# Count tables moved to a right-hand pool whose space layer 2's buffers take over in mid-layer, with the first two row ranges of h1 loaded and split early and one more heavy tile in layer 2

A Trainium2 kernel in Tile, reviewed for correctness before it was run.

## The reference

~~~python
import numpy as np
import jax
import jax.numpy as jnp
def _softmax(x, axis=-1):
    return jax.nn.softmax(x, axis=axis)
def _gelu(x):
    return jax.nn.gelu(x, approximate=True)
def _silu(x):
    return jax.nn.silu(x)
def _sigmoid(x):
    return jax.nn.sigmoid(x)
def _layernorm(x, axis=-1, eps=1e-05):
    m = jnp.mean(x, axis=axis, keepdims=True)
    v = jnp.var(x, axis=axis, keepdims=True)
    return (x - m) / jnp.sqrt(v + eps)
def _scatter_add(tgt, idx, src, axis=0):
    return tgt.at[idx].add(src)
def _segment_sum(src, seg, n):
    return jax.ops.segment_sum(src, seg, n)
kernel_name = 'mk_gnn_resnorm_d1_gnn_r8_f15b8b'
def setup_inputs(seed: int=0):
    np.random.seed(seed)
    _w = jnp.asarray
    def _rec_inputs():
        import jax
        import jax.numpy as jnp
        _gk = jax.random.key(seed)
        x = -0.0002117 + 1 * jax.random.normal(jax.random.fold_in(_gk, 1), (6250, 256), jnp.float32)
        src = jax.random.randint(jax.random.fold_in(_gk, 2), (100000,), 0, 6250, jnp.int32)
        dst = jnp.minimum((6250 * jax.random.uniform(jax.random.fold_in(_gk, 3), (100000,)) ** 2.0).astype(jnp.int32), 49999)
        _o = jnp.argsort(dst, stable=True)
        src = src[_o]
        dst = dst[_o]
        return (x, src, dst)
    x, src, dst = _rec_inputs()
    def _L0_gnn_setup():
        import jax, jax.numpy as jnp
        import numpy as np
        N_NODES = 12500
        N_EDGES = 200000
        NFEAT, NHID, NCLASS = (256, 512, 256)
        def _init_params(key):
            ks = jax.random.split(key, 8)
            s = 0.02
            p = {'W1a': jax.random.normal(ks[0], (NFEAT, NHID), jnp.float32) * s, 'b1a': jnp.zeros((NHID,), jnp.float32), 'W1b': jax.random.normal(ks[1], (NHID, NHID), jnp.float32) * s, 'b1b': jnp.zeros((NHID,), jnp.float32), 'W2a': jax.random.normal(ks[2], (NHID, NHID), jnp.float32) * s, 'b2a': jnp.zeros((NHID,), jnp.float32), 'W2b': jax.random.normal(ks[3], (NHID, NCLASS), jnp.float32) * s, 'b2b': jnp.zeros((NCLASS,), jnp.float32), 'eps1': jnp.zeros((), jnp.float32), 'eps2': jnp.zeros((), jnp.float32)}
            return p
        def _gin_agg(h, src, dst, eps, n_nodes):
            agg = jax.ops.segment_sum(h[src], dst, num_segments=n_nodes)
            return (1.0 + eps) * h + agg
        key = jax.random.key(seed)
        kx, ke, kp = jax.random.split(key, 3)
        x = jax.random.normal(kx, (N_NODES, NFEAT), jnp.float32)
        edge_index = jax.random.randint(ke, (2, N_EDGES), 0, N_NODES, jnp.int64)
        inp = {'x': x, 'edge_index': edge_index}
        inp.update(_init_params(kp))
        return inp
    _L0_gnn_all = _L0_gnn_setup()
    _L0_gnn_in = {k: v for k, v in _L0_gnn_all.items() if k in ('W1a', 'b1a', 'W1b', 'b1b', 'W2a', 'b2a', 'W2b', 'b2b', 'eps1', 'eps2')}
    del _L0_gnn_all
    return {'x': x, 'src': src, 'dst': dst, 'L0_gnn_W1a': _L0_gnn_in['W1a'], 'L0_gnn_b1a': _L0_gnn_in['b1a'], 'L0_gnn_W1b': _L0_gnn_in['W1b'], 'L0_gnn_b1b': _L0_gnn_in['b1b'], 'L0_gnn_W2a': _L0_gnn_in['W2a'], 'L0_gnn_b2a': _L0_gnn_in['b2a'], 'L0_gnn_W2b': _L0_gnn_in['W2b'], 'L0_gnn_b2b': _L0_gnn_in['b2b'], 'L0_gnn_eps1': _L0_gnn_in['eps1'], 'L0_gnn_eps2': _L0_gnn_in['eps2']}
def reference(x, src, dst, L0_gnn_W1a, L0_gnn_b1a, L0_gnn_W1b, L0_gnn_b1b, L0_gnn_W2a, L0_gnn_b2a, L0_gnn_W2b, L0_gnn_b2b, L0_gnn_eps1, L0_gnn_eps2):
    import jax
    import jax.numpy as jnp
    def _L0_gnn_ref(x, edge_index, W1a, b1a, W1b, b1b, W2a, b2a, W2b, b2b, eps1, eps2):
        import jax, jax.numpy as jnp
        import numpy as np
        N_NODES = 12500
        N_EDGES = 200000
        NFEAT, NHID, NCLASS = (256, 512, 256)
        def _init_params(key):
            ks = jax.random.split(key, 8)
            s = 0.02
            p = {'W1a': jax.random.normal(ks[0], (NFEAT, NHID), jnp.float32) * s, 'b1a': jnp.zeros((NHID,), jnp.float32), 'W1b': jax.random.normal(ks[1], (NHID, NHID), jnp.float32) * s, 'b1b': jnp.zeros((NHID,), jnp.float32), 'W2a': jax.random.normal(ks[2], (NHID, NHID), jnp.float32) * s, 'b2a': jnp.zeros((NHID,), jnp.float32), 'W2b': jax.random.normal(ks[3], (NHID, NCLASS), jnp.float32) * s, 'b2b': jnp.zeros((NCLASS,), jnp.float32), 'eps1': jnp.zeros((), jnp.float32), 'eps2': jnp.zeros((), jnp.float32)}
            return p
        def _gin_agg(h, src, dst, eps, n_nodes):
            agg = jax.ops.segment_sum(h[src], dst, num_segments=n_nodes)
            return (1.0 + eps) * h + agg
        src, dst = (edge_index[0], edge_index[1])
        n = x.shape[0]
        h = _gin_agg(x, src, dst, eps1, n)
        h = jax.nn.relu(h @ W1a + b1a)
        h = jax.nn.relu(h @ W1b + b1b)
        h = _gin_agg(h, src, dst, eps2, n)
        h = jax.nn.relu(h @ W2a + b2a)
        out = h @ W2b + b2b
        return out
    edge_index = jnp.stack([src, dst])
    x = _layernorm(x + _L0_gnn_ref(x, edge_index, L0_gnn_W1a, L0_gnn_b1a, L0_gnn_W1b, L0_gnn_b1b, L0_gnn_W2a, L0_gnn_b2a, L0_gnn_W2b, L0_gnn_b2b, L0_gnn_eps1, L0_gnn_eps2), axis=-1)
    return x
~~~

## The kernel before

This version passed the check below.

Parts that the change does not touch are left out, as marked.

~~~python
import heapq
import math
from contextlib import ExitStack
import concourse.bass as bass
import concourse.tile as tile
from concourse import mybir
from concourse.masks import make_identity
from concourse._compat import with_exitstack
F32 = mybir.dt.float32
I32 = mybir.dt.int32
F32R = mybir.dt.float32r
AF = mybir.ActivationFunctionType
ALU = mybir.AluOpType
AX = mybir.AxisListType
P = 128
EPS_LN = 1e-5
GRP = 20
PARTS = 4
SLOTS = 32
BURST = 4
PIECES = 6
THIRDS = 3
EARLY = 2
HEAVY = (9, 7)
BAND = 16
W = 11
WHOLE = 10
NARROW = 4
RANGE = 4
PAIR = 2
PASSED = (2, 4, 3)
BATCH = 4
PACES = (1.15, 1.4)
STEP = 0.6
ADD = 0.5
AHEAD = 4
ACCS = (6, 8)
LAG = 10
LEAST = 4
BLOCKS = 2
BANKS = 8
BANK = 512
SPREAD = 3.0
SPLITS = 2
TILES = 2
SIGMAS = 5.0
FEWER = 4.0
EXACT = 32
PASS = 0.00042
PRODUCT = 0.000475
SYNC = mybir.DependencyInfo(mybir.DependencyClass.Sync, mybir.DependencyReason.DATA)
NACC = 4
GGRP = 6
BLK = 512
def deviation(e, E):
    return SIGMAS * math.sqrt(max(e, 1) * max(1.0 - e / E, 0.0)) + 24
def span(N, E, e, n, sigmas, extra=0):
    per = E * E / (2.0 * N * e)
    root = (sigmas + math.sqrt(sigmas * sigmas + 4 * n)) / 2
    return root * root / per + 1 + extra
def counted(N, E, tiles):
    def node(e):
        return N * min((e + deviation(e, E)) / E, 1.0) ** 2
# ... lines 64 to 87 left out
    return total, taken
def steps(N, E, taken, tiles):
    def reached(c):
        return N * min((c * P + deviation(c * P, E)) / E, 1.0) ** 2
# ... lines 92 to 111 left out
def places(N, E, c, chunks):
    def node(e, side):
        return N * min(max((e + side * deviation(e, E)) / E, 0.0), 1.0) ** 2
    groups, lo, hi = [], [], []
# ... lines 116 to 141 left out
NEXT = (0.03, 0.0)
LINK = {"PE": 0.4, "DVE": 0.2, "ACT": 0.3}
GATHERS = (1.28, 1.265)
LANDINGS = (14.0, 10.0)
LOAD = 6.0
LANDED = 2.5
SUMS = 0.00172
TURN = 0.1
JOIN = (1, 3)
SIDE = 3
MERGE = 0.1
SOWN = 60.0
FETCH = (10.0, 60.0)
PACED = 2.0
LINK_IN = 1.20
SPACED = 6.0
BEGAN = 4.5
ENDING = 3
BEGINS = (0.0, -40.0)
FREES = (20.0, -4.0)
FILL = (0.2, 0.2)
FILLED = ((500.0, 2000.0), (-4.0, 30.0), (580.0, 2000.0))
def dve(n):
    return 0.085 + 0.00105 * n
def act(n):
    return 0.12 + 0.00083 * n
class Event:
    def __init__(self, plan):
        self.plan, self.done, self.waiting = plan, False, []
    def set(self):
        self.done = True
        for w in self.waiting:
            self.plan.at(self.plan.now, self.plan.step, w)
        self.waiting = []
class Count(Event):
    def __init__(self, plan):
        super().__init__(plan)
        self.done, self.n = True, 0
    def more(self, n=1):
        self.n += n
        self.done = not self.n
    def less(self):
        self.plan.then(self.one)
    def one(self):
# ... lines 186 to 188 left out
class Token:
    def __init__(self, room, number):
        self.room, self.number, self.users, self.over = room, number, 1, False
        self.tile = room.make() if room.make else None
    def release(self):
        self.room.plan.then(self.room.back, self)
    def used(self):
# ... lines 196 to 198 left out
class Room:
    make = None
    def __init__(self, plan, size, turns=True):
        self.plan, self.size, self.turns = plan, size, turns
        self.given, self.waiting, self.left = [], [], list(range(size))
    def free(self):
        if not self.turns:
            return bool(self.left)
        return len(self.given) < self.size or self.given[-self.size].over
    def take(self):
        if not self.turns:
            return Token(self, self.left.pop(0))
# ... lines 211 to 213 left out
    def back(self, token):
# ... lines 215 to 217 left out
        while self.waiting and self.free():
            first = min(self.waiting)
            self.waiting.remove(first)
            self.plan.step(first[2], self.take())
class Plan:
    def __init__(self, now, free, between):
        self.now = self.ending = now
        self.between = between
# ... lines 226 to 228 left out
        for e, t in free.items():
            self.at(t, self.grant, e)
    def at(self, t, what, *args):
        self.count += 1
        heapq.heappush(self.events, (t, self.count, what, args))
    def then(self, what, *args):
        self.at(self.ending, what, *args)
    def start(self, process):
# ... lines 237 to 243 left out
    def step(self, process, given=None):
        self.ending = self.now
        self.take(process, self.advance(process, given))
    def take(self, process, ask):
        while ask:
            kind = ask[0]
# ... lines 250 to 258 left out
            elif kind == "get":
                self.count += 1
                ask[1].waiting.append((ask[2], self.count, process))
                return
            elif kind == "rest":
# ... lines 264 to 302 left out
):
    nc = tc.nc
    N, D = x.shape
    E = src.shape[0]
    H = w1a.shape[1]
    KD, KH = D // P, H // P
    NT = -(-N // P)
    NCH = -(-E // P)
    NC, taken = counted(N, E, HEAVY[0])
    STEPS, END, PASSES = steps(N, E, taken, HEAVY[0])
    LOW, HIGH = bounds(N, E, STEPS, END)
    FINE = STEPS[END[1]][0]
    BASE, UNDER = LOW[FINE], W - 1
# ... lines 316 to 319 left out
    NG = len(groups)
    BEGIN = (next(g for g in range(NG) if groups[g][0] == NC), 0)
    SAME = HEAVY[0] == HEAVY[1]
    assert SAME or lo[BEGIN[0]] >= HEAVY[1]
    NCP = groups[-1][0] + PARTS * groups[-1][1]
# ... lines 325 to 330 left out
    KM = max(h - l for l, h in zip(lo, hi)) + 1
    PAD = N
    ROWS = -(-(N + 1 + P) // P) * P
    const = ctx.enter_context(tc.tile_pool(name="const", bufs=1))
    dram = ctx.enter_context(tc.tile_pool(name="dram", bufs=1, space=bass.MemoryType.DRAM))
    h1 = dram.tile([N, H], F32, name="h1")
    order = ctx.enter_context(ExitStack())
    order.enter_context(tc.manual_schedule())
    srcs = const.tile([P, NCP], I32, name="srcs")
    slot = const.tile([P, NCP], mybir.dt.float16, name="slot")
    low = const.tile([P, NC], mybir.dt.float16, name="low")
    spot = const.tile([P, NC], F32, name="spot")
    dst_turned = dram.tile([P, NCP], F32, name="dst_turned")
# ... lines 344 to 346 left out
    COLUMNS = -(-NT * W // 4) * 4
    ident = const.tile([P, P], F32, name="ident")
    make_identity(nc, ident)
    nc.gpsimd.memset(srcs[:, full:], 0)
    iota = const.tile([P, P], F32, name="iota")
    nc.gpsimd.iota(iota, pattern=[[1, P]], base=0, channel_multiplier=0,
                   allow_small_or_imprecise_dtypes=True)
    part = const.tile([P, 1], F32, name="part")
    nc.gpsimd.iota(part, pattern=[[0, 1]], base=0, channel_multiplier=1,
                   allow_small_or_imprecise_dtypes=True)
    parti = const.tile([P, 1], I32, name="parti")
    part32 = const.tile([P, 1], F32, name="part32")
    numbers = const.tile([P, COLUMNS], mybir.dt.float16, name="numbers")
# ... lines 360 to 373 left out
    early = const.tile([P, PIECES * BURST * D], F32, name="early")
    gathered = {}
    last_sum = {}
    def gather(number, i, table, width, *places):
        if i >= len(pieces[number]):
            return
# ... lines 380 to 392 left out
    def together(first, others):
        for o in others:
            tc.add_manual_dep(first.ins, o.ins.name, SYNC, reason="together")
    assert KD * H == KH * D
    wide_w = const.tile([P, KH, H], F32, name="wide_w")
    narrow_w = const.tile([P, KD * H], F32, name="narrow_w")
    w1a_s, w1b_s = narrow_w.rearrange("p (k f) -> p k f", k=KD), wide_w
    w2a_s, w2b_s = wide_w, narrow_w.rearrange("p (k f) -> p k f", k=KH)
    b2b_s = const.tile([P, D], F32, name="b2b_s")
    mask = const.tile([P, KM, NG], F32, name="mask")
    home = const.tile([P, NG], F32, name="home")
    flag = const.tile([1, 1], I32, name="flag")
    start = const.tile([1, NC], I32, name="start")
    zero = const.tile([P, 1], F32, name="zero")
    b1b_s = const.tile([P, H], F32, name="b1b_s")
    eyes = const.tile([P, 2, P], F32R, name="eyes")
    e1 = const.tile([P, 2], F32, name="e1")
    b1a_s = const.tile([P, KH], F32, name="b1a_s")
    b2a_s = const.tile([P, KH], F32, name="b2a_s")
    lneps = const.tile([P, 1], F32, name="lneps")
    wide_of = const.tile([P, NC], mybir.dt.float16, name="wide_of")
    near, lowest = spot, mask[:, 1, :]
    headi, basei = home.bitcast(I32), mask[:, 0, :].bitcast(I32)
    with tc.tile_pool(name="prep", bufs=1) as prep, tc.tile_pool(
        name="prepp", bufs=1, space=bass.MemoryType.PSUM
    ) as prepp:
        dstf = prep.tile([P, NCP], F32, name="dstf")
# ... lines 420 to 422 left out
        HALF = THIRDS * P
# ... lines 424 to 427 left out
        def raw_tail(a, queue, name):
            raw = prep.tile([P, P], I32, name=name)
# ... lines 430 to 444 left out
        dst_raw = [
            prep.tile([P, THIRDS, P], I32, name=f"dst_raw{k}") for k in range(halves)
# ... lines 447 to 450 left out
        warm = prep.tile([P, 1], F32, name="warm")
# ... lines 452 to 454 left out
        first = prep.tile([P, P], F32, name="first")
        nc.vector.memset(first, 0.0)
        nc.vector.memset(first[0:1, :], 1.0)
        last = prep.tile([P, P], F32, name="last")
        nc.scalar.copy(last, ident[:, P - 1 : P].to_broadcast([P, P]))
        ones = prep.tile([P, 1], F16, name="ones")
# ... lines 461 to 479 left out
        highest = prep.tile([P, NC], F32, name="highest")
        least = prep.tile([P, NC], F32, name="least")
        upper = prep.tile([P, ng], F32, name="upper")
# ... lines 483 to 491 left out
        def turn(raw, m, tp, copy, name):
            rawf = prep.tile([P, P], F32, name=name)
            copy(rawf[:m], raw[:m])
            nc.tensor.transpose(tp[:, :m], rawf[:m, :], ident[:m, :m])
        def turn_half(raw, tp, copy, name):
            rawf = prep.tile([P, THIRDS, P], F32, name=name)
# ... lines 498 to 505 left out
        def bank_of():
            return prepp.tile([P, BANK], F32, tag="tp", name="tp", bufs=4)
# ... lines 508 to 512 left out
        src_raw = [
            prep.tile([P, THIRDS, P], I32, name=f"src_raw{k}") for k in range(halves)
# ... lines 515 to 530 left out
        src_f = [prep.tile([P, THIRDS, P], F32, name=f"src_rawf{k}") for k in range(halves)]
        assert NC <= nf and ng <= BANK
        cp = prepp.tile([P, NC], F32, name="cp")
# ... lines 534 to 552 left out
        sloti = prep.tile([P, NCP], I32, name="sloti")
        nc.scalar.copy(sloti, dstf)
        assert PARTS * NG <= BANK
        heads = prepp.tile([P, PARTS * NG], F32, name="heads")
# ... lines 557 to 569 left out
        def violated(do, width, *args, **kw):
            v = prep.tile([P, width], F16, name=f"viol{len(checks)}")
# ... lines 572 to 587 left out
        beyond = prep.tile([P, NCP - full], F32, name="beyond")
# ... lines 589 to 658 left out
        fp = prepp.tile([1, BANK], F32, name="fp")
# ... lines 660 to 671 left out
        fsum = prep.tile([1, 1], F32, name="fsum")
# ... lines 673 to 686 left out
    def second_weights():
        for to, of, n in ((w2a_s, w2a, 1), (w2b_s, w2b, 2)):
            of = of.rearrange("(k p) f -> p k f", p=P)
            for k in range(0, KH, n):
                nc.sync.dma_start(to[:, k : k + n, :], of[:, k : k + n, :])
                yield ("rest", SPACED)
    def rows(t):
        return min(P, N - t * P)
    def in_parts(engine, to, of):
        m = to.shape[0]
        cut = m // 16 * 16
        for a, b in ((0, cut), (cut, m)):
            if a < b:
                engine.dma_start(to[a:b], of[a:b])
    def halve(upper, lower, of):
        nc.scalar.copy(upper, of)
        nc.vector.tensor_tensor(lower, of, upper, op=ALU.subtract)
    def norm(pool, y, m, r):
        st = pool.tile([P, 6], F32, tag="st", name="st", bufs=3)
        nc.vector.bn_stats(st[:m], y[:m])
        mv = pool.tile([P, 2], F32, tag="mv", name="mv", bufs=3)
        nc.vector.bn_aggr(mv[:m], st[:m])
        sd = pool.tile([P, 1], F32, tag="sd", name="sd", bufs=3)
        nc.scalar.activation(sd[:m], mv[:m, 1:2], AF.Sqrt, bias=lneps[:m])
        rs = pool.tile([P, 1], F32, tag="rs", name="rs", bufs=3)
        nc.vector.reciprocal(rs[:m], sd[:m])
        o = pool.tile([P, D], F32, tag="o", name="o", bufs=3)
# ... lines 714 to 717 left out
    def ordered(ctx):
        odram = ctx.enter_context(
            tc.tile_pool(name="odram", bufs=1, space=bass.MemoryType.DRAM)
        )
        ctx.enter_context(tc.manual_schedule())
        line = iota
        ranges = [range(k, min(k + RANGE, NT)) for k in range(0, NT, RANGE)]
        spans = [range(k, min(k + PAIR, NT)) for k in range(0, NT, PAIR)]
        assert RANGE % PAIR == 0 and N // P % PAIR == 0
        U8, U16 = mybir.dt.uint8, mybir.dt.uint16
        kept = [range(1)] + [
            range(max(1, min(ts)), min(HEAVY[1], max(ts) + 1)) for ts in reversed(PASSES)
        ]
        kept = [ts for ts in kept if len(ts)]
        assert [t for ts in kept for t in ts] == list(range(HEAVY[1]))
        counts = [
            odram.tile([P, NT, len(ts) * P], U8 if ts[0] else U16, name=f"counts{ts[0]}")
            for ts in kept
        ]
        halves = odram.tile([N, 2 * D], F32, name="halves")
        def layer(number, ctx, table, width, scale, wa, ba, wb, bias, wide):
            tiles = HEAVY[number - 1]
            once = number == 1
            order = list(reversed(range(BEGIN[number - 1], NG)))
            kk = width // P
            late_ = not once
            keep = ctx.enter_context(tc.tile_pool(name=f"keep{number}", bufs=1))
            loan = ctx.enter_context(tc.tile_pool(name=f"loan{number}", bufs=1))
            psum = ctx.enter_context(
                tc.tile_pool(name=f"psum{number}", bufs=1, space=bass.MemoryType.PSUM)
            )
            bank = [
                psum.tile([P, BANK], F32, tag=f"bank{i}", name=f"bank{i}") for i in range(BANKS)
            ]
            plan = Plan(BEGINS[number - 1], {"PE": FREES[number - 1], "DVE": FREES[number - 1],
                                             "ACT": FREES[number - 1]}, NEXT[number - 1])
            banks = Room(plan, BANKS, False)
            class Tiles(Room):
                def __init__(self, pool, shape, dtype, name, bufs):
                    super().__init__(plan, bufs, False)
                    self.make = lambda: pool.tile(shape, dtype, tag=name, name=name, bufs=bufs)
            def reach(g):
                return range(lo[g] if once or SAME else max(lo[g], tiles), hi[g] + 1)
            last_use, uses = {}, {t: 0 for t in range(NT)}
            for k, g in enumerate(order):
                for t in reach(g):
                    last_use[t] = k
                    uses[t] += 1
            heavy = range(tiles)
            blocks, taken = [], None
            for t in reversed(range(NT)):
                single = last_use.get(t, -1) >= len(order) - ENDING
                if taken and not single and len(taken) < TILES and (t >= tiles or (tiles - 1 - t) % TILES):
                    taken.insert(0, t)
                else:
# ... lines 773 to 776 left out
            block_of = {t: b for b, ts in enumerate(blocks) for t in ts}
            passes = PASSES if once else ()
            pass_of = {t: n for n, ts in enumerate(passes) for t in ts}
            direct = {b for b, ts in enumerate(blocks) if pass_of.get(ts[0])}
            assert all(pass_of.get(t) == pass_of.get(ts[0]) for ts in blocks for t in ts)
            assert not any(uses[t] for b in direct for t in blocks[b])
            need = [
                sum(uses[t] + ((1 if once else len(ranges)) if t < tiles else 0) for t in ts)
                + (b not in direct)
                for b, ts in enumerate(blocks)
            ]
            products = {}
            acc = {}
            ready = {t: Event(plan) for t in range(NT)}
            def settle(t):
                b = block_of[t]
                need[b] -= 1
                if not need[b]:
                    plan.then(plan.start, dense(b))
            places = [early]
            if not once:
                late = keep.tile([P, PIECES * BURST * D], F32, name="late")
                places.append(late)
            arrived = {}
            pool_free = BEGAN if once else 0.0
            def fetch_rows(i):
                nonlocal pool_free
                if i < len(pieces[number]):
                    if not (once and i < PIECES):
                        gathered[i] = gather(number, i, table, width, *places)
                        pool_free = max(pool_free, plan.ending)
                    pool_free += GATHERS[number - 1] * len(pieces[number][i][1])
                    arrived[i] = Event(plan)
# ... lines 810 to 827 left out
            def seeding(bs, want):
                for b in bs:
# ... lines 830 to 840 left out
                    if n < len(ts):
                        m = rows(ts[n])
                        in_parts(nc.sync, a[:m, n, :], table[N - m : N, :])
                        in_parts(nc.sync, a[m:, n, :], table[N - P : N - m, :])
                    plan.start(scaling(b, token))
            held = {}
            link_free = FREES[0] if once else 0.0
            def scaling(b, token):
                nonlocal link_free
                ts = blocks[b]
                a = token.tile
                if once:
                    link_free = max(link_free, plan.now) + LINK_IN
                    yield ("rest", max(LOAD, link_free + LANDED - plan.now))
                else:
                    yield ("rest", LOAD)
                yield ("on", "ACT", act(len(ts) * width), 2)
                nc.scalar.activation(a[:, : len(ts), :], a[:, : len(ts), :], AF.Copy, scale=scale)
                held[b] = token
                for i, t in enumerate(ts):
                    acc[t] = a[:, i, :]
                    plan.then(ready[t].set)
                settle(ts[0])
            def homes():
# ... lines 865 to 1052 left out
            def dense(b):
# ... lines 1054 to 1162 left out
                for i, t in enumerate(ts):
# ... lines 1164 to 1173 left out
                    def finish(token=token, i=i, t=t, m=m, po=po, todo=todo):
                        if once:
                            h_token = yield ("get", h_room, 0)
                            yield ("on", "DVE", dve(H), 1)
                            h = h_token.tile
                            nc.vector.tensor_tensor(h[:m], po[:m], b1b_s[:m], op=ALU.add)
                            token.release()
                            yield ("on", "ACT", act(H) + 0.1, 1)
                            nc.scalar.activation(h[:m], h[:m], AF.Relu)
                            in_parts(nc.scalar, h1[t * P : t * P + m, :], h[:m])
                            h_token.release()
                            if todo.n == 1:
                                unfinished.discard(b)
                        else:
                            st_token = yield ("get", st_room, 0)
                            yield ("on", "DVE", 3 * dve(D) + 0.2, 2)
                            y, st = r[:, i, :], st_token.tile
                            nc.vector.tensor_tensor(y[:m], po[:m], y[:m], op=ALU.add)
                            nc.vector.tensor_tensor(y[:m], y[:m], bias[:m], op=ALU.add)
                            nc.vector.bn_stats(st[:m], y[:m])
                            nc.vector.bn_aggr(mv[:m, i, :], st[:m])
                            token.release()
                            st_token.release()
                        todo.less()
                    todo.more()
                    plan.then(plan.start, finish())
                ht_token.release()
                if not once:
                    yield ("until", todo)
# ... lines 1203 to 1225 left out
                    unfinished.discard(b)
            def whole_rows(ks):
                return min(len(ks), N // P - ks[0])
            def in_rows(ks, to, of):
                for a, b in beside_rows(ks, to, of):
                    in_parts(nc.sync, a, b)
            def out_rows(ks, to, of):
                for a, b in beside_rows(ks, of, to):
                    in_parts(nc.sync, b, a)
            def beside_rows(ks, tile_, table_):
                n = whole_rows(ks)
                some = []
                if n:
                    some.append((
                        tile_[:, :n],
                        table_[ks[0] * P : (ks[0] + n) * P].rearrange("(k p) d -> p k d", p=P),
                    ))
                if n < len(ks):
                    some.append((tile_[: rows(ks[n]), n], table_[ks[n] * P : N]))
                return some
            cf_room = Tiles(loan, [P, max(PASSED) * P] if once else [P, RANGE, P], F32R, "cf", 3)
            if once:
                raw_room = Tiles(loan, [P, RANGE, width], F32, "raw", 1)
                scratch = raw_room.take()
            def second_products():
                xr_room = Tiles(loan, [P, RANGE, width], F32R, "xr", 2)
                upper_room = Tiles(loan, [P, RANGE, width], F32R, "upper", 2)
                ci_rooms = [
                    Tiles(
                        loan, [P, RANGE, len(ts) * P], U8 if ts[0] else U16, f"ci{ts[0]}", 2
                    )
                    for ts in kept
                ]
                sown_room = Tiles(loan, [P, TILES, width], F32, "sown", 1)
                rs = list(reversed(range(len(ranges))))
                halved = {r: Event(plan) for r in rs}
                turned = {(r, t): Event(plan) for r in rs for t in heavy}
                factors = {}
                halves_of = {}
                copied = {t: Event(plan) for t in heavy}
                def rows_of():
                    for r in rs:
                        ks = ranges[r]
                        xr_token = yield ("get", xr_room, 0)
                        xr = xr_token.tile
                        in_rows(ks, xr.bitcast(F32), table)
                        yield ("rest", LOAD + 3.0)
                        upper_token = yield ("get", upper_room, 0)
                        upper = upper_token.tile
                        halves_of[r] = xr_token, upper_token
                        whole = xr.bitcast(F32)
                        todo = Count(plan)
                        for j, k in enumerate(ks):
                            m = rows(k)
                            token = yield ("get", banks, 2)
                            yield ("on", "ACT", 2 * act(width), 3)
                            nc.scalar.copy(upper[:m, j, :], whole[:m, j, :])
                            nc.scalar.copy(bank[token.number][:m, :width], whole[:m, j, :])
                            def lower(j=j, m=m, token=token):
                                yield ("on", "DVE", dve(width), 3)
                                nc.vector.tensor_tensor(
                                    xr[:m, j, :], bank[token.number][:m, :width], upper[:m, j, :],
                                    op=ALU.subtract,
                                )
                                token.release()
                                todo.less()
                            todo.more()
                            plan.then(plan.start, lower())
                        yield ("until", todo)
                        plan.then(halved[r].set)
                def counts_of():
                    for r in rs:
                        n = len(ranges[r])
                        for ts, room, of in zip(kept, ci_rooms, counts):
                            token = yield ("get", room, 0)
                            token.users = len(ts)
                            ci = token.tile
                            nc.sync.dma_start(ci[:, :n, :], of[:, ranges[r][0] : ranges[r][0] + n, :])
                            for i, t in enumerate(ts):
                                plan.start(converting(r, t, n, token, i * P))
                order_ = [Event(plan) for _ in range(len(rs) * tiles + 1)]
                order_[0].set()
                def converting(r, t, n, token, a):
                    i = (len(ranges) - 1 - r) * tiles + t
                    yield ("rest", LOAD)
                    yield ("until", order_[i])
                    cf_token = yield ("get", cf_room, 0)
# ... lines 1313 to 1368 left out
                def multiplying():
                    for r in rs:
                        ks = ranges[r]
                        for t in heavy:
# ... lines 1373 to 1377 left out
                            cf = factors[r, t].tile
                            for j, k in enumerate(ks):
                                m = rows(k)
                                for of in (upper, xr):
                                    nc.tensor.matmul(
                                        bank[token.number][:, :width], cf[:m, j, :], of[:m, j, :],
                                        start=(j == 0 and of is upper),
                                        stop=(j == len(ks) - 1 and of is xr),
                                    )
                            factors[r, t].release()
                            if t == heavy[-1]:
                                for h in halves_of[r]:
                                    h.release()
                            plan.then(plan.start, taking(token, t))
                for p in (giving(), rows_of(), counts_of(), multiplying()):
                    plan.start(p)
            if once:
                at = loan.tile([P, NT, -(-(tiles * P + UNDER - BASE) // 4) * 4], U8, name="at")
                at_first = loan.tile([P, NT, P + UNDER + UNDER % 2], U16, name="at_first")
                counted_to = [Event(plan) for _ in STEPS]
                wanted = {}
                for t in PASSES[0]:
                    wanted.setdefault(block_of[t], Event(plan))
            def first_products():
                xh_room = Tiles(loan, [P, PAIR, 2, width], F32R, "xh", 3)
                product_room = Tiles(loan, [P, kk, PASSED[0] * P], F32, "product", 1)
                xh_of = {}
                halved = {(n, r): Event(plan) for n in range(len(PASSES)) for r in range(len(spans))}
                made = {(n, k): Event(plan) for n in range(len(PASSES)) for k in range(NT)}
                stored = [Event(plan) for _ in spans]
                factors = {}
                def splitting():
                    yield ("rest", 60.0)
                    for r, ks in enumerate(ranges):
                        raw = yield ("get", raw_room, 0)
                        in_rows(ks, raw.tile, table)
# ... lines 1414 to 1456 left out
                def factoring():
                    for n, ts in enumerate(PASSES):
# ... lines 1459 to 1467 left out
                        for k in range(NT):
                            token = yield ("get", cf_room, 0)
                            yield ("on", "ACT", act(c) + 0.1 * (not least), 1)
                            if not least:
                                nc.scalar.copy(
                                    token.tile[:, :P], at_first[:, k, UNDER : UNDER + P]
                                )
                            a = P * (not least)
                            o = least * P - BASE + UNDER
                            if a < c:
                                nc.scalar.copy(token.tile[:, a:c], at[:, k, o + a : o + c])
                            factors[n, k] = token
                            plan.then(made[n, k].set)
                            if k + 1 in ends:
                                plan.start(saving(ts, ranges[ends.index(k + 1)]))
                ends = [ks[-1] + 1 for ks in ranges]
                def saving(ts, ks):
                    yield ("rest", 0.1)
                    some = slice(ks[0], ks[-1] + 1)
                    for us, to in zip(kept, counts):
                        if us[0] in ts:
                            of = at_first if not us[0] else at
                            a = us[0] * P - (BASE if us[0] else 0) + UNDER
                            nc.sync.dma_start(
                                to[:, some, :], of[:, some, a : a + len(us) * P]
                            )
                def multiplying():
                    for n, ts in enumerate(PASSES):
                        if not n:
                            for t in ts:
                                wanted[block_of[t]].set()
                        least, c = min(ts), len(ts) * P
                        tokens = []
                        for q, ks in enumerate(spans):
                            for k in ks:
                                yield ("until", made[n, k])
                            yield ("until", halved[n, q])
                            while len(tokens) < kk:
                                tokens.append((yield ("get", banks, 0)))
                            yield ("on", "PE", 0.05 + 0.235 * len(ks) * len(ts), 1)
                            xh = xh_of[n, q].tile
                            for j, k in enumerate(ks):
                                m = rows(k)
                                factor = factors[n, k].tile[:m, :c]
# ... lines 1512 to 1719 left out
    def general(ctx):
        ctx.enter_context(tc.manual_schedule())
        gdram = ctx.enter_context(
            tc.tile_pool(name="gdram", bufs=1, space=bass.MemoryType.DRAM)
        )
        edge = ctx.enter_context(tc.tile_pool(name="gedge", bufs=3))
        dense = ctx.enter_context(tc.tile_pool(name="gdense", bufs=2))
        for _ in first_weights():
            pass
        after = ctx.enter_context(tc.tile_pool(name="gsecond", bufs=1))
        w2a_s = after.tile([P, KH, H], F32, name="w2a_s")
        nc.sync.dma_start(w2a_s, w2a.rearrange("(k p) f -> p k f", p=P))
        w2b_s = after.tile([P, KH, D], F32, name="w2b_s")
        nc.sync.dma_start(w2b_s, w2b.rearrange("(k p) f -> p k f", p=P))
        acc1 = [gdram.tile([ROWS, D], F32, name=f"acc1_{k}") for k in range(NACC)]
        acc2 = [gdram.tile([ROWS, H], F32, name=f"acc2_{k}") for k in range(NACC)]
        before = edge.tile([P, P], F32, name="before", bufs=1)
# ... lines 1737 to 1741 left out
        spare = edge.tile([P, 1], F32, name="spare", bufs=1)
        nc.vector.tensor_scalar(spare, part, float(N + 1), None, op0=ALU.add)
        to = edge.tile([P, NCP], F32, name="to", bufs=1)
# ... lines 1745 to 1750 left out
        move = edge.tile([P, NCP], F32, name="move", bufs=1)
        nc.vector.tensor_scalar(move, to, -1.0, spare, op0=ALU.mult, op1=ALU.add)
        add_to = edge.tile([P, NCP], I32, name="add_to", bufs=1)
        zeros = edge.tile([P, 1600], F32, name="zeros", bufs=1)
# ... lines 1755 to 1769 left out
        for t in range(NT):
            m = rows(t)
            r = dense.tile([P, D], F32, tag="r", name="r", bufs=3)
            nc.sync.dma_start(r[:m], x[t * P : t * P + m, :])
            s = dense.tile([P, D], F32, tag="seed1", name="seed1", bufs=3)
# ... lines 1775 to 1779 left out
        def aggregate(ctx, table, width, accs, find_rows):
            edge = ctx.enter_context(tc.tile_pool(name=f"gsums{width}", bufs=2))
            psum = ctx.enter_context(
                tc.tile_pool(name=f"gsump{width}", bufs=1, space=bass.MemoryType.PSUM)
# ... lines 1784 to 1787 left out
            def gather(c0):
                if c0 >= NCH:
                    return
                g = edge.tile([P, GGRP, width], F32, tag="g", name="g")
# ... lines 1792 to 1799 left out
            def transposed(c0):
                pt = psum.tile([P, GGRP, P], F32, tag="pt", name="pt")
# ... lines 1802 to 1806 left out
            def select(c0, pt):
                n = min(GGRP, NCH - c0)
                cs = slice(c0, c0 + n)
                sel = edge.tile([P, GGRP, P], F32, tag="sel", name="sel", bufs=3)
# ... lines 1811 to 1814 left out
                if find_rows:
                    earlier = edge.tile([P, GGRP], F32, tag="earlier", name="earlier")
                    for i in range(n):
                        scr = edge.tile([P, P], F32, tag="scr", name="scr")
# ... lines 1819 to 1822 left out
                    off = edge.tile([P, GGRP], F32, tag="off", name="off")
# ... lines 1824 to 1831 left out
            for c0 in starts:
                g, sel = gathered.pop(c0), selected.pop(c0)
                sums = []
                for i in range(min(GGRP, NCH - c0)):
                    ps = psum.tile([P, width], F32, tag="ps", name="ps", bufs=GGRP)
# ... lines 1837 to 1840 left out
                for i, ps in enumerate(sums):
                    c = c0 + i
                    m = edge.tile([P, width], F32, tag="m", name="m", bufs=2 * GGRP)
# ... lines 1844 to 1850 left out
        def mlp(ctx, accs, width, wa, ba, wb, wide, finish):
            psum = ctx.enter_context(
                tc.tile_pool(name=f"gmlp{width}", bufs=4, space=bass.MemoryType.PSUM)
            )
            kk = width // P
            for n0 in range(0, N, BLK):
                nb = min(BLK, N - n0)
                z = dense.tile([P, BLK // P, width], F32, tag="z", name="z", bufs=1)
                zt = dense.tile([P, kk, BLK], F32, tag="zt", name="zt", bufs=1)
                turned = []
                for i, o in enumerate(range(0, nb, P)):
                    m = min(P, nb - o)
                    parts = []
                    for a in accs:
                        p = dense.tile([P, width], F32, tag="part", name="part", bufs=NACC + 2)
# ... lines 1866 to 1870 left out
                    pt = psum.tile([P, kk, P], F32, tag="pt", name="pt")
# ... lines 1872 to 1878 left out
                ht = dense.tile([P, KH, BLK], F32, tag="ht", name="ht", bufs=1)
                hidden = []
                for f in range(KH):
                    ph = psum.tile([P, BLK], F32, tag="ph", name="ph")
# ... lines 1883 to 1891 left out
                for o in range(0, nb, P):
                    m = min(P, nb - o)
                    po = psum.tile([P, wide], F32, tag="ph", name="po")
# ... lines 1895 to 1902 left out
        def finish1(r, m, po):
            t = dense.tile([P, H], F32, tag="h1t", name="h1t")
            nc.vector.tensor_tensor(t[:m], po[:m], b1b_s[:m], op=ALU.add)
            h = dense.tile([P, H], F32, tag="h1r", name="h1r")
            nc.scalar.activation(h[:m], t[:m], AF.Relu)
            nc.scalar.dma_start(h1[r : r + m, :], h[:m])
            s = dense.tile([P, H], F32, tag="seed2", name="seed2")
            nc.vector.tensor_scalar(s[:m], h[:m], e1[:m, 1:2], None, op0=ALU.mult)
            nc.scalar.dma_start(acc2[0][r : r + m, :], s[:m])
        def finish2(r, m, po):
            res = dense.tile([P, D], F32, tag="r", name="r", bufs=3)
            nc.sync.dma_start(res[:m], x[r : r + m, :])
            y = dense.tile([P, D], F32, tag="y", name="y", bufs=3)
# ... lines 1916 to 1934 left out
_INS = ['x', 'src', 'dst', 'L0_gnn_W1a', 'L0_gnn_b1a', 'L0_gnn_W1b', 'L0_gnn_b1b', 'L0_gnn_W2a',
        'L0_gnn_b2a', 'L0_gnn_W2b', 'L0_gnn_b2b', 'L0_gnn_eps1', 'L0_gnn_eps2']
_OUTS = [((6250, 256), 'float32')]
def kernel(**inputs):
# ... lines 1939 to 1945 left out
    for name in _INS:
        a = _np.ascontiguousarray(inputs[name])
        arrays[f"in_{name}_dram"] = a
        args.append(nc.dram_tensor(f"in_{name}_dram", a.shape, _mybir.dt.from_np(a.dtype), kind="ExternalInput").ap())
    for i, (shape, dtype) in enumerate(_OUTS):
        dt = _mybir.dt.from_np(_np.dtype(dtype))
        args.append(nc.dram_tensor(f"out_{i}_dram", shape, dt, kind="ExternalOutput").ap())
# ... lines 1953 to 1958 left out
~~~

## The change

The count tables `at` and `at_first` go into a right-side pool that closes once layer 1 has factored and saved them. A second right-side pool then takes the space and holds layer 2's `xr`, `upper`, factor and count buffers, so the last two row ranges of `h1` can be loaded and halved while layer 1 is still finishing. Layer 2 handles eight tiles instead of seven through count products. Pools that follow one another wait tile by tile instead of pool by pool.

~~~diff
--- before.py
+++ after.py
@@ -20,14 +20,15 @@
 BURST = 4
 PIECES = 6
 THIRDS = 3
 EARLY = 2
-HEAVY = (9, 7)
+HEAVY = (9, 8)
 BAND = 16
 W = 11
 WHOLE = 10
 NARROW = 4
 RANGE = 4
+SOONER = 2
 PAIR = 2
 PASSED = (2, 4, 3)
 BATCH = 4
 PACES = (1.15, 1.4)
@@ -734,18 +735,35 @@
             odram.tile([P, NT, len(ts) * P], U8 if ts[0] else U16, name=f"counts{ts[0]}")
             for ts in kept
         ]
         halves = odram.tile([N, 2 * D], F32, name="halves")
+        side = ExitStack()
+        sides = side.enter_context(tc.tile_pool(name="side1", bufs=1, side="right"))
+        at = sides.tile([P, NT, -(-(HEAVY[0] * P + UNDER - BASE) // 4) * 4], U8, name="at")
+        at_first = sides.tile([P, NT, P + UNDER + UNDER % 2], U16, name="at_first")
+        views = {}
+        def make_views():
+            side.close()
+            pool = ctx.enter_context(tc.tile_pool(name="side2", bufs=1, side="right", reuse_waits="tile"))
+            def some(name, count, shape, dtype):
+                views[name] = [
+                    pool.tile([P] + shape, dtype, name=f"{name}{i}") for i in range(count)
+                ]
+            some("xr", 2, [RANGE, H], F32R)
+            some("upper", 2, [RANGE, H], F32R)
+            some("cfs", 3, [RANGE, P], F32R)
+            for ts in kept:
+                some(f"ci{ts[0]}_", 2, [RANGE, len(ts) * P], U8 if ts[0] else U16)
         def layer(number, ctx, table, width, scale, wa, ba, wb, bias, wide):
             tiles = HEAVY[number - 1]
             once = number == 1
             order = list(reversed(range(BEGIN[number - 1], NG)))
             kk = width // P
             late_ = not once
-            keep = ctx.enter_context(tc.tile_pool(name=f"keep{number}", bufs=1))
-            loan = ctx.enter_context(tc.tile_pool(name=f"loan{number}", bufs=1))
+            keep = ctx.enter_context(tc.tile_pool(name=f"keep{number}", bufs=1, reuse_waits="tile"))
+            loan = ctx.enter_context(tc.tile_pool(name=f"loan{number}", bufs=1, reuse_waits="tile"))
             psum = ctx.enter_context(
-                tc.tile_pool(name=f"psum{number}", bufs=1, space=bass.MemoryType.PSUM)
+                tc.tile_pool(name=f"psum{number}", bufs=1, space=bass.MemoryType.PSUM, reuse_waits="tile")
             )
             bank = [
                 psum.tile([P, BANK], F32, tag=f"bank{i}", name=f"bank{i}") for i in range(BANKS)
             ]
@@ -755,8 +773,16 @@
             class Tiles(Room):
                 def __init__(self, pool, shape, dtype, name, bufs):
                     super().__init__(plan, bufs, False)
                     self.make = lambda: pool.tile(shape, dtype, tag=name, name=name, bufs=bufs)
+            class Views(Room):
+                def __init__(self, views):
+                    super().__init__(plan, len(views), False)
+                    self.views = views
+                def take(self):
+                    token = super().take()
+                    token.tile = self.views[token.number]
+                    return token
             def reach(g):
                 return range(lo[g] if once or SAME else max(lo[g], tiles), hi[g] + 1)
             last_use, uses = {}, {t: 0 for t in range(NT)}
             for k, g in enumerate(order):
@@ -787,8 +813,9 @@
             ]
             products = {}
             acc = {}
             ready = {t: Event(plan) for t in range(NT)}
+            written = {t: Event(plan) for t in range(NT)}
             def settle(t):
                 b = block_of[t]
                 need[b] -= 1
                 if not need[b]:
@@ -853,9 +880,9 @@
                     link_free = max(link_free, plan.now) + LINK_IN
                     yield ("rest", max(LOAD, link_free + LANDED - plan.now))
                 else:
                     yield ("rest", LOAD)
-                yield ("on", "ACT", act(len(ts) * width), 2)
+                yield ("on", "ACT", act(len(ts) * width), 2 if once else 4)
                 nc.scalar.activation(a[:, : len(ts), :], a[:, : len(ts), :], AF.Copy, scale=scale)
                 held[b] = token
                 for i, t in enumerate(ts):
                     acc[t] = a[:, i, :]
@@ -1180,8 +1207,9 @@
                             token.release()
                             yield ("on", "ACT", act(H) + 0.1, 1)
                             nc.scalar.activation(h[:m], h[:m], AF.Relu)
                             in_parts(nc.scalar, h1[t * P : t * P + m, :], h[:m])
+                            plan.then(written[t].set)
                             h_token.release()
                             if todo.n == 1:
                                 unfinished.discard(b)
                         else:
@@ -1242,57 +1270,54 @@
                     ))
                 if n < len(ks):
                     some.append((tile_[: rows(ks[n]), n], table_[ks[n] * P : N]))
                 return some
-            cf_room = Tiles(loan, [P, max(PASSED) * P] if once else [P, RANGE, P], F32R, "cf", 3)
+            cf_room = Tiles(loan, [P, max(PASSED) * P], F32R, "cf", 3) if once else Views(views["cfs"])
+            def halving(ks, xr, upper, width, first, todo):
+                whole = xr.bitcast(F32)
+                for j, k in enumerate(ks):
+                    m = rows(k)
+                    token = yield ("get", banks, first - 1)
+                    yield ("on", "ACT", 2 * act(width), first)
+                    nc.scalar.copy(upper[:m, j, :], whole[:m, j, :])
+                    nc.scalar.copy(bank[token.number][:m, :width], whole[:m, j, :])
+                    def lower(j=j, m=m, token=token):
+                        yield ("on", "DVE", dve(width), first)
+                        nc.vector.tensor_tensor(
+                            xr[:m, j, :], bank[token.number][:m, :width], upper[:m, j, :],
+                            op=ALU.subtract,
+                        )
+                        token.release()
+                        todo.less()
+                    todo.more()
+                    plan.then(plan.start, lower())
             if once:
                 raw_room = Tiles(loan, [P, RANGE, width], F32, "raw", 1)
                 scratch = raw_room.take()
             def second_products():
-                xr_room = Tiles(loan, [P, RANGE, width], F32R, "xr", 2)
-                upper_room = Tiles(loan, [P, RANGE, width], F32R, "upper", 2)
-                ci_rooms = [
-                    Tiles(
-                        loan, [P, RANGE, len(ts) * P], U8 if ts[0] else U16, f"ci{ts[0]}", 2
-                    )
-                    for ts in kept
-                ]
+                xr_room, upper_room = Views(views["xr"]), Views(views["upper"])
+                ci_rooms = [Views(views[f"ci{ts[0]}_"]) for ts in kept]
                 sown_room = Tiles(loan, [P, TILES, width], F32, "sown", 1)
                 rs = list(reversed(range(len(ranges))))
                 halved = {r: Event(plan) for r in rs}
                 turned = {(r, t): Event(plan) for r in rs for t in heavy}
                 factors = {}
                 halves_of = {}
                 copied = {t: Event(plan) for t in heavy}
                 def rows_of():
-                    for r in rs:
+                    for i, r in enumerate(rs):
                         ks = ranges[r]
                         xr_token = yield ("get", xr_room, 0)
                         xr = xr_token.tile
-                        in_rows(ks, xr.bitcast(F32), table)
-                        yield ("rest", LOAD + 3.0)
+                        if i >= SOONER:
+                            in_rows(ks, xr.bitcast(F32), table)
+                            yield ("rest", LOAD + 3.0)
                         upper_token = yield ("get", upper_room, 0)
-                        upper = upper_token.tile
                         halves_of[r] = xr_token, upper_token
-                        whole = xr.bitcast(F32)
-                        todo = Count(plan)
-                        for j, k in enumerate(ks):
-                            m = rows(k)
-                            token = yield ("get", banks, 2)
-                            yield ("on", "ACT", 2 * act(width), 3)
-                            nc.scalar.copy(upper[:m, j, :], whole[:m, j, :])
-                            nc.scalar.copy(bank[token.number][:m, :width], whole[:m, j, :])
-                            def lower(j=j, m=m, token=token):
-                                yield ("on", "DVE", dve(width), 3)
-                                nc.vector.tensor_tensor(
-                                    xr[:m, j, :], bank[token.number][:m, :width], upper[:m, j, :],
-                                    op=ALU.subtract,
-                                )
-                                token.release()
-                                todo.less()
-                            todo.more()
-                            plan.then(plan.start, lower())
-                        yield ("until", todo)
+                        if i >= SOONER:
+                            todo = Count(plan)
+                            yield from halving(ks, xr, upper_token.tile, width, 3, todo)
+                            yield ("until", todo)
                         plan.then(halved[r].set)
                 def counts_of():
                     for r in rs:
                         n = len(ranges[r])
@@ -1391,10 +1416,8 @@
                             plan.then(plan.start, taking(token, t))
                 for p in (giving(), rows_of(), counts_of(), multiplying()):
                     plan.start(p)
             if once:
-                at = loan.tile([P, NT, -(-(tiles * P + UNDER - BASE) // 4) * 4], U8, name="at")
-                at_first = loan.tile([P, NT, P + UNDER + UNDER % 2], U16, name="at_first")
                 counted_to = [Event(plan) for _ in STEPS]
                 wanted = {}
                 for t in PASSES[0]:
                     wanted.setdefault(block_of[t], Event(plan))
@@ -1478,9 +1501,23 @@
                                 nc.scalar.copy(token.tile[:, a:c], at[:, k, o + a : o + c])
                             factors[n, k] = token
                             plan.then(made[n, k].set)
                             if k + 1 in ends:
+                                saved.more()
                                 plan.start(saving(ts, ranges[ends.index(k + 1)]))
+                    plan.start(sooner())
+                saved = Count(plan)
+                def sooner():
+                    yield ("until", saved)
+                    make_views()
+                    for i, r in enumerate(reversed(range(len(ranges) - SOONER, len(ranges)))):
+                        ks = ranges[r]
+                        for k in ks:
+                            yield ("until", written[k])
+                        xr = views["xr"][i]
+                        in_rows(ks, xr.bitcast(F32), h1[:, :])
+                        yield ("rest", LOAD + 3.0)
+                        yield from halving(ks, xr, views["upper"][i], H, 8, Count(plan))
                 ends = [ks[-1] + 1 for ks in ranges]
                 def saving(ts, ks):
                     yield ("rest", 0.1)
                     some = slice(ks[0], ks[-1] + 1)
@@ -1490,8 +1527,9 @@
                             a = us[0] * P - (BASE if us[0] else 0) + UNDER
                             nc.sync.dma_start(
                                 to[:, some, :], of[:, some, a : a + len(us) * P]
                             )
+                    saved.less()
                 def multiplying():
                     for n, ts in enumerate(PASSES):
                         if not n:
                             for t in ts:
~~~

## The check

The check is the build for the chip, then a run in the instruction-level simulator with its race detector on. The run must end, and the outputs must be finite and agree with the reference within bounds. The ways it can end:

A. it passes
B. a data race: two accesses to the same memory (SBUF, PSUM or DRAM) that nothing orders, a PSUM bank conflict among them
C. a semaphore race: a wait that different increments can meet, or an increment or clear that is not ordered with a wait and can change what the wait sees
D. deadlock or hang: instructions wait on each other for ever, whether the build finds the cycle, the simulator stops, or the run times out
E. NaN or inf turns up in an output or on the way
F. wrong values: finite, but they differ from the reference by more than the check allows
G. a read of memory that was never written or still holds another tile's data, or an access out of bounds
H. the build refuses the kernel: no space, an operand or instruction that the hardware rules do not allow, or a check of the builder such as low-precision accumulation
I. the chip stops the program with an error

## The review, before the run

**Closing `side1` while its tiles are in use.** This place deserves the least trust. The visible readers of `at` and `at_first` are the ACT copies in `factoring` and the DMAs in `saving`.
- `plan.start(sooner())` stands after the loop over `PASSES`, so every factor copy has been issued by then.
- `saved.more()` runs before each `saving` starts, and `saved.less()` follows its DMAs. That is 13 ranges × 3 passes on both sides, 39 against 39.
- The count may touch zero between passes, but nobody waits on it then. When `sooner` asks, the last `saving` is still in its 0.1 rest, so it waits.
- The counting writes are out of sight. The last pass holds tile 0 and needs the lowest chunks, so no count step should remain after it.

The first writes into `side2` then depend on released tiles whose accessors all come earlier in program order. No cycle follows from that.

**Pool order.** `side1` is alone on the right when it closes, while `keep1` and `loan1` are on the left. `make_views` closes over the `ctx` of `ordered`, so `side2` survives layer 1's exit and reaches layer 2.

**Space.** Per partition, `side2` holds:
- `xr` 16 KiB and `upper` 16 KiB;
- `cfs` 6 KiB;
- counts 2 + 2 + 4 + 1 KiB.

That is about 47 KiB. `side1` has `at_first` at 49·138·2, about 13 KiB, and `at` at roughly 49·1060, about 51 KiB, if BASE is near 100. Layer 2's total grows by at most the new 1 KiB count pair. The names (`xr0`, `ci1_0`, `ci7_0`) are distinct.

**Early rows against layer 2's tokens.** `sooner` fills `views["xr"][0]` with range 12 and `[1]` with range 11. `rows_of` takes views 0 and 1 from `left` for the same ranges, in the same order, and skips load and halving for `i < SOONER`. Range 12 is tile 48 alone with 106 rows, and every use is cut with `[:m, j, :]`, so no unwritten row is read. Layer 1's plan must drain before layer 2 takes all eight PSUM banks, so the late `lower` steps are emitted first.

**h1 through DRAM.** `written[k]` is set after `in_parts(nc.scalar, h1[...])` has been issued. The tracked DRAM tile orders the later `nc.sync` read behind that DMA's completion. Tiles 44 to 48 finish early because the groups run in reverse.

**Banks in `halving`.** ACT writes the bank, DVE reads it and then `token.release()` frees it. The width is H = 512, exactly one 2 KiB bank as the Trainium skill's PSUM page gives it. Low priority can delay these steps but holds no bank for ever.

**Views instead of fresh tiles.** The same tile is rewritten under a new token. Reuse is ordered by ordinary write-after-read tracking, and tokens return only after the consumers are issued. `Views.take` overrides the path that `Room.back` uses.

**HEAVY = (9, 8).**
- `kept` becomes 0, 1–2, 3–6 and 7, which satisfies its assert. Tile 7 is saved in the first pass since `us[0] in ts`, and its slice ends one tile before the end of `at`.
- Layer 2's blocks become four pairs, against three pairs and a single before, so the accumulator count is unchanged.
- Every edge of tile 7 must lie below chunk NC: `lo[BEGIN[0]] >= HEAVY[1]`. With NC near 329, e = 42112 and the deviation is about 805. Then 6250·0.41307² is about 1066, which is tile 8.3, so `lo` is 8 and the assert holds with about six chunks to spare. A coarser rounding of NC in the hidden lines would break it.
- `reach` starts at 8 in layer 2, so tile 7 is not summed twice.

**Numerics.** The split into `upper` and remainder is the same code moved. Counts of a source and target pair in U8 are far from 255.

What stays open is the hidden part: NC's exact value, group alignment, layer 2's free SBUF, and how `reuse_waits="tile"` treats overlapping tiles. None of these shows a concrete fault.

Chances: A 0.73, B 0.06, C 0.01, D 0.04, E 0.01, F 0.03, G 0.04, H 0.07, I 0.01.

Forecast: A.

## The result

The version passed the check. It also gave the right result on a Trainium2 chip.

## Why

**What the run settles.** The build, the simulator with its race detector and a chip run all accepted this version. No run with a part left out is shown, so each small slip below is not run.

**Giving up the count tables.** `side.close()` runs inside `make_views`, which `sooner` reaches only past `yield ("until", saved)`.
- In `factoring`, `saved.more()` stands before `plan.start(saving(...))`, and `saved.less()` stands after the DMA loop of `saving`. With 13 ranges and 3 passes that is 39 of each.
- `plan.start(sooner())` follows the loop over `PASSES`. Every factor copy out of `at` and `at_first` is therefore issued, and the last `saving` is still in its 0.1 rest, so the count is above zero.
- In code order the printed readers of the tables come first and the first writes into `side2` come later. The writes can wait for the readers, and no printed reader waits for those writes.

Had `saved.more()` stood inside `saving` after its rest, the count could have read zero while a save was still to be issued. The pool would then have closed before that DMA.

**Reading h1 early.** `written[t]` is set after `in_parts(nc.scalar, h1[...], h[:m])`, and `sooner` waits for `written[k]` for every tile of its range. The load is thus emitted after the store, and the dependence through the DRAM tile `h1` orders them. Without that wait the load could be emitted first and read rows that were never written.

**The hand-over to layer 2.** `sooner` walks ranges 12 and 11 and puts them in `views["xr"][0]` and `[1]`. `rows_of` walks `rs` from 12 down and takes tokens with `self.left.pop(0)`, so it also gets 0 for range 12 and 1 for range 11. Both sides use the same `SOONER`, and both `upper` lists follow the same order. An ascending loop in `sooner` would have swapped the two ranges; range 12 fills only 106 rows of one tile, so layer 2's products for range 11 would also have read rows of view 1 that nothing had written. This also needs the early loads and halvings, the late `lower` steps included, to be emitted before layer 2 reads those views; the lines that drain the plan are left out.

**PSUM in `halving`.** ACT fills the bank, DVE reads it in `lower`, and `token.release()` comes after that. This is the old code with the priority as a parameter, and `first - 1` gives the old 2 for the value 3.

**The eighth heavy tile.** Three lines keep tile 7 counted once.
- `max(lo[g], tiles)` starts layer 2's groups at tile 8.
- `kept` gains a range holding tile 7, provided that `PASSES` splits the nine tiles as `PASSED` suggests. Its slice of `at` ends at 8·128 − BASE + UNDER, one tile before the 9·128 − BASE + UNDER columns.
- `assert SAME or lo[BEGIN[0]] >= HEAVY[1]` requires that the planned lowest tile of the group starting at NC is 8 or above, so tile 7's edges all lie in the counted chunks as long as the edges keep to the planned bounds. The build got past this assert.

**Space.** By the printed shapes `side2` needs about 47 KiB per partition, mostly moved from `loan2`. The build found room.

**Not settled.** The exact meaning of `reuse_waits="tile"`, the exact NC, the addresses of the two side pools and the hidden count steps are not shown. The clean race detector says only that the waits sufficed in this run.

## On a chip

A simulator pass leaves real DMA and engine timing open; here a Trainium2 run also gave the right result, which rests on the result shown, and neither result says whether the change made the kernel faster. The Trainium skill's page on PSUM states that two engines in one bank and quadrant at once raise an error and can corrupt data, so the order ACT write, DVE read, release in `halving` (from the code) matters on the chip.

## The review in hindsight

The forecast was A and the version passed. The deciding step was the first: the review went through the visible readers of `at` and `at_first`, counted "39 against 39", and noticed that "the last `saving` is still in its 0.1 rest", so `sooner` cannot pass its wait too early. The second was matching view numbers to row ranges on both sides of the layer boundary.

The tile 7 step was also the right one: it tied the new `HEAVY` value to the assert on `lo[BEGIN[0]]` and worked a margin of about six chunks. That margin rests on "NC near 329", given without a derivation, because the lines that compute NC are left out. The assert itself, checked at build, carries the point. The size of `at` likewise rests on a guess for BASE. Both were marked as estimates or as open, and neither changed the outcome.

## What to carry to other kernels

When a buffer's space is handed over in mid-kernel, list every reader and writer of the old tile, check that each is issued before the pool closes, and check what makes the first writes to the new tiles wait until they have finished; a counter used for this must be raised before the work starts and lowered after its last access is issued. When one phase fills buffers that the next phase takes by number, walk both orders and compare which index holds which range. When a tuning constant moves work from one path to another, check that the two paths still cover each item exactly once, and look for the assert that says so.
